# A change to a kernel

A Trainium2 kernel in Tile. Each change is traced through the code before it is run; then its result is given, and at the end why.

## The inputs

From the reference program:

~~~python
kernel_name = 'mk_perceiver_d1_seqx_r2_40a6de'
~~~

The reference program's inputs, by name, type and shape:

~~~text
x: float32 [4, 128, 512]
ctx_1024: float32 [4, 2048, 512]
L0_xattn_Wq: float32 [512, 512]
L0_xattn_bq: float32 [512]
L0_xattn_Wk: float32 [512, 512]
L0_xattn_bk: float32 [512]
L0_xattn_Wv: float32 [512, 512]
L0_xattn_bv: float32 [512]
L0_xattn_Wo: float32 [512, 512]
L0_xattn_bo: float32 [512]
L0_attn_Wq: float32 [512, 512]
L0_attn_Wk: float32 [512, 512]
L0_attn_Wv: float32 [512, 512]
L0_attn_Eq: float32 [129, 32]
L0_attn_Ek: float32 [129, 32]
L0_attn_Ev: float32 [129, 32]
L0_ffn_Wq: float32 [512, 512]
L0_ffn_bq: float32 [512]
L0_ffn_Wk: float32 [512, 512]
L0_ffn_bk: float32 [512]
L0_ffn_Wv: float32 [512, 512]
L0_ffn_bv: float32 [512]
L0_ffn_Wp: float32 [512, 512]
L0_ffn_bp: float32 [512]
L0_ffn_Wr: float32 [15, 512]
L0_ffn_br: float32 [15]
L0_ffn_Ws: float32 [2, 512]
L0_ffn_bs: float32 [2]
L0_ffn_temperature: float32 [16, 1, 1]
L0_ffn_query_embedding: float32 [16, 1, 32]
~~~

## The kernel

This version passes the check below.

~~~python
import math
from contextlib import ExitStack
import concourse.bass as bass
import concourse.tile as tile
from concourse import mybir
from concourse.masks import make_identity
from concourse._compat import with_exitstack
F32 = mybir.dt.float32
AF = mybir.ActivationFunctionType
ALU = mybir.AluOpType
AX = mybir.AxisListType
@with_exitstack
def perceiver_layer(ctx: ExitStack, tc: tile.TileContext, a: dict, out: bass.AP):
    nc = tc.nc
    P = 128
    B, T, D = a["x"].shape
    H = 16
    HD = D // H
    C = D // P
    NH = P // HD
    NK = a["ctxT"].shape[0]
    NF = H * B
    NR = a["attn_Ek"].shape[0]
    MAXD = (NR - 1) // 2
    SCALE = 1.0 / math.sqrt(HD)
    PSUM = bass.MemoryType.PSUM
    const = ctx.enter_context(tc.tile_pool(name="const", bufs=1))
    wpool = ctx.enter_context(tc.tile_pool(name="w", bufs=3))
    xpool = ctx.enter_context(tc.tile_pool(name="x", bufs=1))
    tpool = ctx.enter_context(tc.tile_pool(name="xT", bufs=1))
    tmp = ctx.enter_context(tc.tile_pool(name="tmp", bufs=2))
    small = ctx.enter_context(tc.tile_pool(name="small", bufs=2))
    dram = ctx.enter_context(tc.tile_pool(name="dram", bufs=1, space=bass.MemoryType.DRAM))
    def load_w(name, eng):
        w = wpool.tile([P, C, D], F32, tag="w", name=f"w_{name}")
        eng.dma_start(out=w, in_=a[name].rearrange("(c p) o -> p c o", p=P))
        return w
    def load_const(name, shape, src, pool=const):
        t = pool.tile(shape, F32, tag=name, name=name)
        nc.gpsimd.dma_start(out=t, in_=src)
        return t
    def load_row(name, n, pool=const):
        return load_const(f"row_{name}", [P, n], a[name].partition_broadcast(P), pool)
    s1 = ctx.enter_context(ExitStack())
    ctp = s1.enter_context(tc.tile_pool(name="s1_ct", bufs=3))
    cts = {}
    def load_ctx(n):
        cts[n] = ctp.tile([P, C, B * T], F32, tag="ct", name=f"ct{n}")
        return cts[n]
    wk = wpool.tile([P, C, D], F32, tag="w", name="w_xattn_Wk")
    load_ctx(0)
    for k in range(C):
        nc.sync.dma_start(out=cts[0][:, k, :], in_=a["ctxT"][0, :, k, :])
        nc.scalar.dma_start(out=wk[:, k, :], in_=a["xattn_Wk"][k * P : (k + 1) * P, :])
    bk = load_const("bk", [P, C], a["xattn_bk"])
    bq = load_const("bq", [P, C], a["xattn_bq"])
    x1 = xpool.tile([P, B, D], F32, tag="x", name="x1")
    for b in range(B):
        nc.sync.dma_start(out=x1[:, b, :], in_=a["x"][b])
    wq = load_w("xattn_Wq", nc.scalar)
    wv = load_w("xattn_Wv", nc.sync)
    bv_row = load_row("xattn_bv", D)
    nc.sync.dma_start(out=load_ctx(1), in_=a["ctxT"][1])
    ident = const.tile([P, P], F32, tag="ident", name="ident")
    make_identity(nc, ident)
    eps = const.tile([P, 1], F32, tag="eps", name="eps")
    nc.gpsimd.memset(eps, 1e-5)
    bo_row = load_row("xattn_bo", D)
    fbk = load_const("fbk", [P, C], a["ffn_bk"])
    temp = load_row("ffn_temperature", H)
    es, es_last = {}, {}
    for n in ("Ek", "Eq", "Ev"):
        es[n] = const.tile([NR - 1, HD], F32, tag=n, name=f"e_{n}")
        nc.gpsimd.dma_start(out=es[n], in_=a[f"attn_{n}"][0 : NR - 1, :])
        es_last[n] = const.tile([1, HD], F32, tag=f"{n}_last", name=f"e_{n}_last")
        nc.gpsimd.dma_start(out=es_last[n], in_=a[f"attn_{n}"][NR - 1 : NR, :])
    sp = const.tile([P, H], F32, tag="sp", name="sp")
    def softplus():
        spa = small.tile([P, H], F32, tag="spa", name="spa")
        nc.vector.tensor_scalar_mul(spa, temp, -1.0)
        nc.vector.tensor_tensor(spa, spa, temp, ALU.max)
        nc.scalar.activation(spa, spa, AF.Exp, scale=-1.0)
        nc.vector.tensor_scalar_add(spa, spa, 1.0)
        nc.scalar.activation(spa, spa, AF.Ln)
        nc.vector.tensor_scalar_max(sp, temp, 0.0)
        nc.vector.tensor_tensor(sp, sp, spa, ALU.add)
    NG4 = NH
    WS = 2 * T + NG4
    tabk = const.tile([P, 2 * T], F32, tag="tabk", name="tabk")
    tabq = const.tile([P, 2 * T], F32, tag="tabq", name="tabq")
    pos = const.tile([P, T], F32, tag="pos", name="pos")
    ev_dram = dram.tile([2 * T, HD], F32, tag="ev_dram", name="ev_dram")
    pos_dram = dram.tile([1, 2 * T], F32, tag="pos_dram", name="pos_dram")
    def relative_tables(rel, bank):
        sel = {}
        for rev in (True, False):
            lo, hi = T - 1 - MAXD + NG4 - 1, T - 1 + MAXD + NG4 - 1
            s = rel.tile([NR - 1, WS], F32, tag=f"sel{rev}", name=f"sel{rev}")
            e = rel.tile([1, WS], F32, tag=f"sel_last{rev}", name=f"sel_last{rev}")
            nc.gpsimd.memset(s, 0.0)
            nc.gpsimd.affine_select(
                out=s,
                in_=s,
                compare_op=ALU.not_equal,
                fill=1.0,
                base=-hi if rev else lo,
                pattern=[[1 if rev else -1, WS]],
                channel_multiplier=1,
            )
            nc.gpsimd.memset(e, 0.0)
            first, last = slice(0, lo + 1), slice(hi, WS)
            nc.gpsimd.memset(s[0:1, last if rev else first], 1.0)
            nc.gpsimd.memset(e[:, first if rev else last], 1.0)
            sel[rev] = s, e
        ones = rel.tile([HD, 1], F32, tag="ones", name="ones")
        nc.gpsimd.memset(ones, 1.0)
        flip = rel.tile([P, T], F32, tag="flip", name="flip")
        nc.gpsimd.memset(flip, 0.0)
        nc.gpsimd.affine_select(
            out=flip,
            in_=flip,
            compare_op=ALU.not_equal,
            fill=1.0,
            base=1 - T,
            pattern=[[1, T]],
            channel_multiplier=1,
        )
        yield
        def table(name, rev):
            ps = bank(f"t{name}{rev}")[0:HD, 0:WS]
            nc.tensor.matmul(ps, lhsT=es[name], rhs=sel[rev][0], start=True, stop=False)
            nc.tensor.matmul(ps, lhsT=es_last[name], rhs=sel[rev][1], start=False, stop=True)
            return ps
        for tab, name, rev in ((tabq, "Eq", False), (tabk, "Ek", True)):
            ps = table(name, rev)
            for g in range(NG4):
                at = NG4 - 1 - g
                nc.scalar.copy(tab[g * HD : (g + 1) * HD, :], ps[:, at : at + 2 * T])
        ekf = rel.tile([HD, 2 * T], F32, tag="ekf", name="ekf")
        nc.scalar.copy(ekf, table("Ek", False)[:, NG4 - 1 : NG4 - 1 + 2 * T])
        nc.gpsimd.tensor_tensor(ekf, ekf, tabq[0:HD, :], ALU.mult)
        for k in range(2):
            ps = bank(f"tev{k}")[:, 0:HD]
            cols = slice(NG4 - 1 + k * P, NG4 - 1 + (k + 1) * P)
            nc.tensor.matmul(ps, lhsT=sel[True][0][:, cols], rhs=es["Ev"], start=True, stop=False)
            nc.tensor.matmul(ps, lhsT=sel[True][1][:, cols], rhs=es_last["Ev"], start=False, stop=True)
            evs = rel.tile([P, HD], F32, tag=f"evs{k}", name=f"evs{k}")
            nc.scalar.copy(evs, ps)
            nc.sync.dma_start(out=ev_dram[k * P : (k + 1) * P, :], in_=evs)
        yield
        ps = bank("pps")
        nc.tensor.matmul(ps[0:1, 0 : 2 * T], lhsT=ones, rhs=ekf, start=True, stop=True)
        prow = rel.tile([1, 2 * T], F32, tag="prow", name="prow")
        nc.scalar.copy(prow, ps[0:1, 0 : 2 * T])
        nc.sync.dma_start(out=pos_dram, in_=prow)
        posr = rel.tile([P, T], F32, tag="posr", name="posr")
        nc.sync.dma_start(out=posr, in_=bass.AP(pos_dram.tensor, pos_dram.offset, [[1, P], [1, T]]))
        yield
        ps = bank("pflip")[:, 0:T]
        nc.tensor.matmul(ps, lhsT=posr, rhs=flip, start=True, stop=True)
        nc.scalar.copy(pos, ps)
        yield
    def layernorm_T(xt, pool, n):
        st = small.tile([P, B, 6], F32, tag="st", name=f"st{n}")
        mv = small.tile([P, B, 2], F32, tag="mv", name=f"mv{n}")
        for b in range(B):
            nc.vector.bn_stats(st[:, b, :], xt[:, b, :])
            nc.vector.bn_aggr(mv[:, b, :], st[:, b, :])
        rstd = small.tile([P, B], F32, tag="rstd", name=f"rstd{n}")
        nc.scalar.activation(rstd, mv[:, :, 1], AF.Sqrt, bias=eps)
        nc.vector.reciprocal(rstd, rstd)
        xT = tpool.tile([P, C, B * T], F32, tag="xT", name=f"xT{n}")
        for b in range(B):
            xn = tmp.tile([P, D], F32, tag="xn", name=f"xn{n}_{b}")
            nc.vector.tensor_scalar(
                xn, xt[:, b, :], mv[:, b, 0:1], rstd[:, b : b + 1], ALU.subtract, ALU.mult
            )
            transpose_to(xT[:, :, b * T : (b + 1) * T], xn, pool, f"xT{n}_{b}")
        return xT
    def transpose_to(dst, src, pool, n):
        ps = pool.tile([P, C * P], F32, tag="ps", name=f"ps_{n}")
        for c in range(C):
            nc.tensor.transpose(ps[:, c * P : (c + 1) * P], src[:, c * P : (c + 1) * P], ident)
        nc.scalar.copy(dst, ps.rearrange("p (c t) -> p c t", c=C))
    def project_T(ps, w, src, c):
        for k in range(C):
            nc.tensor.matmul(
                ps, lhsT=w[:, k, c * P : (c + 1) * P], rhs=src[:, k, :], start=(k == 0), stop=(k == C - 1)
            )
    def project(ps, w, src, b):
        for k in range(C):
            nc.tensor.matmul(
                ps, lhsT=src[:, k, b * T : (b + 1) * T], rhs=w[:, k, :], start=(k == 0), stop=(k == C - 1)
            )
    with s1:
        big = s1.enter_context(tc.tile_pool(name="s1", bufs=1))
        ktp = s1.enter_context(tc.tile_pool(name="s1_kt", bufs=4))
        vp = s1.enter_context(tc.tile_pool(name="s1_v", bufs=9))
        sc = s1.enter_context(tc.tile_pool(name="s1_sc", bufs=10))
        red = s1.enter_context(tc.tile_pool(name="s1_red", bufs=1))
        ps_g = s1.enter_context(tc.tile_pool(name="s1_ps", bufs=2, space=PSUM))
        ps_s = s1.enter_context(tc.tile_pool(name="s1_ps_s", bufs=1, space=PSUM))
        ps_o = s1.enter_context(tc.tile_pool(name="s1_ps_o", bufs=1, space=PSUM))
        ps_m = s1.enter_context(tc.tile_pool(name="s1_ps_m", bufs=1, space=PSUM))
        s1.enter_context(tc.manual_schedule())
        def bank(n):
            return ps_g.tile([P, 512], F32, tag="ps", name=f"ps_{n}")
        def banks(n):
            return ps_s.tile([P, NH, B * T], F32, tag="pss", name=f"ps4_{n}")
        HALF = NH * B * T // 2
        stat = ps_m.tile([P, 4, T], F32, tag="stat", name="stat")
        kT, v, sg, pss, mxs, sms, zs = {}, {}, {}, {}, {}, {}, {}
        def keys(n, c):
            ps = bank(f"k{n}_{c}")
            project_T(ps, wk, cts[n], c)
            keys_out(n, c, ps)
        def keys_out(n, c, ps):
            kT[n, c] = ktp.tile([P, B * T], F32, tag="kT", name=f"kT{n}_{c}")
            nc.scalar.activation(kT[n, c], ps, AF.Identity, bias=bk[:, c : c + 1])
        def values(n, b):
            v[n, b] = vp.tile([P, D], F32, tag="v", name=f"v{n}_{b}")
            ps = bank(f"v{n}_{b}")
            project(ps, wv, cts[n], b)
            nc.scalar.copy(v[n, b], ps)
            nc.gpsimd.tensor_tensor(v[n, b], v[n, b], bv_row, ALU.add)
        def scores(n, c):
            ps = banks(f"s{n}_{c}")
            for b in range(B):
                cols = slice(b * T, (b + 1) * T)
                for i in range(NH):
                    rows = slice(i * HD, (i + 1) * HD)
                    nc.tensor.matmul(
                        ps[:, i, cols], lhsT=kT[n, c][rows, cols], rhs=qT[rows, c, cols], start=True, stop=True
                    )
            pss[n, c] = ps.rearrange("p i f -> p (i f)")
            sg[n, c] = sc.tile([P, NH * B * T], F32, tag="sg", name=f"sg{n}_{c}")
            nc.scalar.copy(sg[n, c], pss[n, c])
        def largest(n, c):
            lo, hi = pss[n, c][:, 0:HALF], pss[n, c][:, HALF:]
            if c == 0:
                mxs[n] = red.tile([P, HALF], F32, tag="mx", name=f"mx{n}")
                nc.vector.tensor_tensor(mxs[n], sg[n, c][:, 0:HALF], hi, ALU.max)
            else:
                nc.vector.tensor_tensor(mxs[n], mxs[n], lo, ALU.max)
                nc.vector.tensor_tensor(mxs[n], mxs[n], hi, ALU.max)
        def fold_tail(eng, t, out, op):
            w = HALF // 2
            while w > T:
                eng.tensor_tensor(t[:, 0:w], t[:, 0:w], t[:, w : 2 * w], op)
                w //= 2
            eng.tensor_tensor(out, t[:, 0:w], t[:, w : 2 * w], op)
        def largest_tail(n):
            fold_tail(nc.vector, mxs[n], stat[:, n % 2, :], ALU.max)
        def over(n, c, row, op):
            g = sg[n, c].rearrange("p (f q) -> p f q", q=T)
            nc.vector.tensor_tensor(g, g, stat[:, row, :].unsqueeze(1).to_broadcast([P, NH * B, T]), op)
        def shifted(n, c):
            over(n, c, n % 2, ALU.subtract)
        def scaled(n, c):
            over(n, c, 2 + n % 2, ALU.mult)
        def exponentials_of(n, c):
            nc.scalar.activation(sg[n, c], sg[n, c], AF.Exp, scale=SCALE)
        def fold(eng, t, g, first):
            if first:
                eng.tensor_tensor(t, g[:, 0:HALF], g[:, HALF:], ALU.add)
            else:
                eng.tensor_tensor(t, t, g[:, 0:HALF], ALU.add)
                eng.tensor_tensor(t, t, g[:, HALF:], ALU.add)
        def total(n, c):
            if c == 0:
                sms[n] = red.tile([P, HALF], F32, tag="sm", name=f"sm{n}")
            fold(nc.gpsimd, sms[n], sg[n, c], c == 0)
        def total_tail(eng, n):
            zs[n] = small.tile([P, T], F32, tag="z", name=f"z{n}")
            fold_tail(eng, sms[n], zs[n], ALU.add)
        def inverse(n):
            nc.vector.reciprocal(stat[:, 2 + n % 2, :], zs[n])
        pso = {}
        def attend(n, c):
            pso[n, c] = ps = ps_o.tile([P, B * T], F32, tag="pso", name=f"pso{n}_{c}")
            for b in range(B):
                for i in range(NH):
                    h = c * NH + i
                    f = i * B + b
                    nc.tensor.matmul(
                        ps[i * HD : (i + 1) * HD, b * T : (b + 1) * T],
                        lhsT=v[n, b][:, h * HD : (h + 1) * HD],
                        rhs=sg[n, c][:, f * T : (f + 1) * T],
                        start=True,
                        stop=True,
                    )
        def accumulate(n, c):
            if n == 0:
                nc.vector.tensor_copy(acc[:, c, :], pso[n, c])
            else:
                nc.vector.tensor_tensor(acc[:, c, :], pso[n, c], acc[:, c, :], ALU.add)
        ps = banks("k0")
        for k in range(C):
            for c in range(C):
                nc.tensor.matmul(
                    ps[:, c, :],
                    lhsT=wk[:, k, c * P : (c + 1) * P],
                    rhs=cts[0][:, k, :],
                    start=(k == 0),
                    stop=(k == C - 1),
                )
        xT = layernorm_T(x1, ps_g, 0)
        for c in range(C):
            keys_out(0, c, ps[:, c, :])
        qT = big.tile([P, C, B * T], F32, tag="qT", name="qT")
        for c in range(C):
            ps = bank(f"q{c}")
            project_T(ps, wq, xT, c)
            nc.scalar.activation(qT[:, c, :], ps, AF.Identity, bias=bq[:, c : c + 1])
        wo = load_w("xattn_Wo", nc.scalar)
        acc = tpool.tile([P, C, B * T], F32, tag="xT", name="acc")
        for b in range(B):
            nc.gpsimd.tensor_tensor(x1[:, b, :], x1[:, b, :], bo_row, ALU.add)
        done = None
        for n in range(NK):
            if 0 < n < NK - 1:
                nc.sync.dma_start(out=load_ctx(n + 1), in_=a["ctxT"][n + 1])
            for c in range(C):
                if n:
                    keys(n, c)
                    if done:
                        attend(*done)
                    if c == 0:
                        largest_tail(n - 1)
                    shifted(n - 1, c)
                    exponentials_of(n - 1, c)
                    total(n - 1, c)
                    if c == C - 1:
                        total_tail(nc.gpsimd, n - 1)
                if n != 1:
                    values(max(n - 1, 0), c)
                scores(n, c)
                if n >= 2:
                    if c == 0:
                        inverse(n - 2)
                    scaled(n - 2, c)
                    if done:
                        accumulate(*done)
                    done = n - 2, c
                largest(n, c)
            if n == 1:
                softplus()
        m, n = NK - 2, NK - 1
        tables = relative_tables(big, bank)
        next(tables)
        attend(*done)
        accumulate(*done)
        largest_tail(n)
        for c in range(C):
            values(n, c)
            shifted(n, c)
            exponentials_of(n, c)
            if c < C // 2:
                total(n, c)
            if c == 0:
                inverse(m)
                inv = small.tile([P, T], F32, tag="inv", name="inv")
                nc.scalar.copy(inv, stat[:, 2 + m % 2, :])
        scaled(m, 0)
        attend(m, 0)
        accumulate(m, 0)
        for c in (1, 2):
            g = sg[m, c].rearrange("p (f q) -> p f q", q=T)
            nc.gpsimd.tensor_tensor(g, g, inv.unsqueeze(1).to_broadcast([P, NH * B, T]), ALU.mult)
        sm = red.tile([P, HALF], F32, tag="mx", name="sm_last")
        for c in range(C // 2, C):
            fold(nc.vector, sm, sg[n, c], c == C // 2)
        nc.vector.tensor_tensor(sms[n], sms[n], sm, ALU.add)
        total_tail(nc.vector, n)
        inverse(n)
        next(tables)
        out_ps = banks("out")
        def project_out(k):
            for b in range(B):
                nc.tensor.matmul(
                    out_ps[:, b, :],
                    lhsT=acc[:, k, b * T : (b + 1) * T],
                    rhs=wo[:, k, :],
                    start=(k == 0),
                    stop=(k == C - 1),
                )
        scaled(n, 0)
        attend(m, 1)
        accumulate(m, 1)
        attend(n, 0)
        scaled(n, 1)
        next(tables)
        accumulate(n, 0)
        scaled(n, 2)
        attend(m, 2)
        accumulate(m, 2)
        attend(n, 1)
        project_out(0)
        accumulate(n, 1)
        scaled(m, 3)
        scaled(n, 3)
        attend(n, 2)
        project_out(1)
        accumulate(n, 2)
        attend(m, 3)
        accumulate(m, 3)
        attend(n, 3)
        project_out(2)
        accumulate(n, 3)
        project_out(3)
        next(tables)
        for b in range(B):
            nc.vector.tensor_tensor(x1[:, b, :], out_ps[:, b, :], x1[:, b, :], ALU.add)
    awq = load_w("attn_Wq", nc.sync)
    awk = load_w("attn_Wk", nc.sync)
    awv = load_w("attn_Wv", nc.sync)
    with ExitStack() as s2:
        big = s2.enter_context(tc.tile_pool(name="s2", bufs=1))
        one = s2.enter_context(tc.tile_pool(name="s2_one", bufs=1))
        ps1 = s2.enter_context(tc.tile_pool(name="s2_ps", bufs=4, space=PSUM))
        ps4 = s2.enter_context(tc.tile_pool(name="s2_ps4", bufs=1, space=PSUM))
        def bank(n):
            return ps1.tile([P, 512], F32, tag="ps", name=f"s2_{n}")
        def banks(n):
            return ps4.tile([P, 4, 512], F32, tag="ps4", name=f"s2_{n}")
        NJ = T // NG4
        z = big.tile([P, NJ, NG4, NF], F32, tag="z", name="z")
        nc.gpsimd.memset(z, 0.0)
        ev_win = big.tile([P, T, HD], F32, tag="ev", name="ev_win")
        nc.sync.dma_start(
            out=ev_win.rearrange("p j d -> p (j d)"),
            in_=bass.AP(ev_dram.tensor, ev_dram.offset, [[HD, P], [1, T * HD]]),
        )
        HV = HD + 1
        v = one.tile([P, B, H, HV], F32, tag="v", name="v2")
        nc.gpsimd.memset(v[:, :, :, HD:HV], 1.0)
        def spread(src):
            for g in range(NG4):
                for i in range(NH):
                    from_ = src[i * HD : (i + 1) * HD].rearrange("p c (b j g) -> p g j c b", b=B, g=NG4)
                    to = z[g * HD : (g + 1) * HD].rearrange("p j g (c i b) -> p g i j c b", i=NH, b=B)
                    (nc.scalar.copy if i % 2 else nc.vector.tensor_copy)(to[:, g, i], from_[:, g])
        def by_position(tab, n, evacuate):
            for j in range(0, NJ, 2):
                ps = bank(f"{n}{j}")
                for k in range(2):
                    s = T - 1 - NG4 * (j + k)
                    nc.tensor.matmul(
                        ps[:, k * 256 : (k + 1) * 256],
                        lhsT=tab[:, s : s + T],
                        rhs=z[:, j + k].rearrange("p g f -> p (g f)"),
                        start=True,
                        stop=True,
                    )
                evacuate(slice(NG4 * j, NG4 * (j + 2)), ps.rearrange("p (l f) -> p f l", f=NF))
        xT = layernorm_T(x1, ps1, 1)
        qT = one.tile([P, C, B * T], F32, tag="qT", name="qT2")
        kT = one.tile([P, C, B * T], F32, tag="kT", name="kT2")
        for c in range(C):
            ps = bank(f"q{c}")
            project_T(ps, awq, xT, c)
            (nc.scalar.copy if c % 2 else nc.vector.tensor_copy)(qT[:, c, :], ps)
        spread(qT)
        for c in range(C):
            ps = bank(f"k{c}")
            project_T(ps, awk, xT, c)
            (nc.scalar.copy if c % 2 else nc.vector.tensor_copy)(kT[:, c, :], ps)
        rk = big.tile([P, NF, T], F32, tag="rk", name="rk")
        lg = big.tile([P, NF, T], F32, tag="lg", name="lg")
        def evacuate_rk(ls, ps):
            (nc.scalar.copy if ls.start % 16 else nc.vector.tensor_copy)(rk[:, :, ls], ps)
        def evacuate_lg(ms, ps):
            nc.vector.tensor_tensor(
                lg[:, :, ms], ps, pos[:, ms].unsqueeze(1).to_broadcast([P, NF, 2 * NG4]), ALU.add
            )
        by_position(tabk, "rk", evacuate_rk)
        spread(kT)
        for b in range(B):
            ps = bank(f"v{b}")
            project(ps, awv, xT, b)
            nc.scalar.copy(v[:, b, :, 0:HD], ps.rearrange("p (h d) -> p h d", d=HD))
        by_position(tabq, "lg", evacuate_lg)
        eT = big.tile([P, NF, T], F32, tag="z", name="eT2")
        nm = one.tile([P, NF], F32, tag="nm", name="nm2")
        for c in range(C):
            ps = banks(f"l{c}")
            for b in range(B):
                cols = slice(b * T, (b + 1) * T)
                for i in range(NH):
                    rows = slice(i * HD, (i + 1) * HD)
                    nc.tensor.matmul(
                        ps[:, i, cols],
                        lhsT=qT[rows, c, cols],
                        rhs=kT[rows, c, cols],
                        start=(b == 0),
                        stop=False,
                        skip_group_check=True,
                    )
            for i in range(NH):
                h = c * NH + i
                fs = slice(h * B, (h + 1) * B)
                for b in range(B):
                    nc.tensor.matmul(
                        ps[:, i, b * T : (b + 1) * T],
                        lhsT=rk[:, h * B + b, :],
                        rhs=ident,
                        start=False,
                        stop=True,
                        skip_group_check=True,
                    )
                nc.vector.tensor_tensor(
                    lg[:, fs, :], ps[:, i].rearrange("p (b m) -> p b m", b=B), lg[:, fs, :], ALU.add
                )
                nc.vector.tensor_reduce(nm[:, fs], lg[:, fs, :], axis=AX.X, op=ALU.max)
                nc.vector.tensor_scalar_mul(nm[:, fs], nm[:, fs], -SCALE)
                for f in range(fs.start, fs.stop):
                    nc.scalar.activation(
                        lg[:, f, :], lg[:, f, :], AF.Exp, bias=nm[:, f : f + 1], scale=SCALE
                    )
                pt = bank(f"t{h}")
                for b in range(B):
                    nc.tensor.transpose(pt[:, b * T : (b + 1) * T], lg[:, h * B + b, :], ident)
                (nc.scalar.copy if i % 2 else nc.vector.tensor_copy)(
                    eT[:, fs, :], pt.rearrange("p (b l) -> p b l", b=B)
                )
        oev = one.tile([P, C, B, T], F32, tag="qT", name="oev")
        NJ8 = 8
        for j0 in range(0, NJ, NJ8):
            ps = banks(f"e{j0}").rearrange("p n (k x) -> p (n k) x", k=2)
            for j in range(NJ8):
                l0 = NG4 * (j0 + j)
                nc.tensor.matmul(
                    ps[:, j],
                    lhsT=ev_win[:, T - NG4 - l0 : T - l0, :].rearrange("p g d -> p (g d)"),
                    rhs=eT[:, :, l0 : l0 + NG4].rearrange("p f g -> p g f"),
                    start=True,
                    stop=True,
                )
            for g in range(NG4):
                rows = slice((NG4 - 1 - g) * HD, (NG4 - g) * HD)
                from_ = ps[rows].rearrange("p j (g c i b) -> p g i c b j", g=NG4, i=NH, b=B)
                for i in range(NH):
                    to = oev[i * HD : (i + 1) * HD].rearrange("p c b (j g) -> p g c b j", g=NG4)
                    (nc.scalar.copy if i % 2 else nc.vector.tensor_copy)(
                        to[:, g, :, :, j0 : j0 + NJ8], from_[:, g, i]
                    )
        o = one.tile([P, B, D], F32, tag="kT", name="o2")
        rs = one.tile([P, B, H], F32, tag="rs", name="rs2")
        H2 = H // 2
        for b in range(B):
            for n in range(2):
                ps = bank(f"o{b}{n}")[:, 0 : H2 * HV].rearrange("p (h d) -> p h d", d=HV)
                for j in range(H2):
                    h = n * H2 + j
                    nc.tensor.matmul(
                        ps[:, j, :],
                        lhsT=eT[:, h * B + b, :],
                        rhs=v[:, b, h, :],
                        start=(j == 0),
                        stop=False,
                        skip_group_check=True,
                    )
                for k in range(2):
                    nc.tensor.matmul(
                        ps[:, k * NH : (k + 1) * NH, 0:HD],
                        lhsT=oev[:, 2 * n + k, b, :],
                        rhs=ident,
                        start=False,
                        stop=True,
                        skip_group_check=True,
                    )
                hs = slice(n * H2, (n + 1) * H2)
                nc.vector.reciprocal(rs[:, b, hs], ps[:, :, HD])
                nc.vector.tensor_tensor(
                    o[:, b, hs.start * HD : hs.stop * HD].rearrange("p (h d) -> p h d", d=HD),
                    ps[:, :, 0:HD],
                    rs[:, b, hs].unsqueeze(2).to_broadcast([P, H2, HD]),
                    ALU.mult,
                )
            nc.vector.tensor_tensor(x1[:, b, :], x1[:, b, :], o[:, b, :], ALU.add)
    fwq = load_w("ffn_WqT", nc.sync)
    fwk = load_w("ffn_WkT", nc.sync)
    fwv = load_w("ffn_WvT", nc.sync)
    fwp = load_w("ffn_WpT", nc.sync)
    with ExitStack() as s3:
        big = s3.enter_context(tc.tile_pool(name="s3", bufs=2))
        one = s3.enter_context(tc.tile_pool(name="s3_one", bufs=1))
        psp = s3.enter_context(tc.tile_pool(name="s3_ps", bufs=8, space=PSUM))
        def bank(n):
            return psp.tile([P, 512], F32, tag="ps", name=f"s3_{n}")
        fbq_row = load_row("ffn_bq", D, one)
        fbv_row = load_row("ffn_bv", D, one)
        fbp_row = load_row("ffn_bp", D, one)
        qe_row = load_row("ffn_query_embedding", D, one)
        brs_row = load_row("ffn_brs", H + 1, one)
        wrs = load_const("wrs", [P, C, H + 1], a["ffn_Wrs"], one)
        xT = layernorm_T(x1, psp, 2)
        for b in range(B):
            nc.gpsimd.tensor_tensor(x1[:, b, :], x1[:, b, :], fbp_row, ALU.add)
        q = one.tile([P, B, D], F32, tag="q", name="q3")
        ss = one.tile([P, B, H], F32, tag="ss", name="ss3")
        for b in range(B):
            ps = bank(f"q{b}")
            project(ps, fwq, xT, b)
            nc.vector.tensor_tensor(q[:, b, :], ps, fbq_row, ALU.add)
            sq = tmp.tile([P, D], F32, tag="xn", name=f"sq{b}")
            nc.scalar.activation(sq, q[:, b, :], AF.Square)
            nc.vector.tensor_reduce(ss[:, b, :], sq.rearrange("p (h d) -> p h d", d=HD), axis=AX.X, op=ALU.add)
        nc.scalar.activation(ss, ss, AF.Sqrt)
        nc.vector.reciprocal(ss, ss)
        qT = one.tile([P, C, B * T], F32, tag="qT", name="qT3")
        spb = sp.unsqueeze(2).to_broadcast([P, H, HD])
        for b in range(B):
            qb = q[:, b, :]
            heads = qb.rearrange("p (h d) -> p h d", d=HD)
            nc.vector.tensor_tensor(heads, heads, ss[:, b, :].unsqueeze(2).to_broadcast([P, H, HD]), ALU.mult)
            nc.vector.tensor_tensor(qb, qb, qe_row, ALU.add)
            nc.vector.tensor_tensor(heads, heads, spb, ALU.mult)
            transpose_to(qT[:, :, b * T : (b + 1) * T], qb, psp, f"qT3_{b}")
        kT = one.tile([P, C, B * T], F32, tag="kT", name="kT3")
        for c in range(C):
            ps = bank(f"k{c}")
            project_T(ps, fwk, xT, c)
            nc.scalar.activation(kT[:, c, :], ps, AF.Identity, bias=fbk[:, c : c + 1])
        v = one.tile([P, B, D], F32, tag="v", name="v3")
        for b in range(B):
            ps = bank(f"v{b}")
            project(ps, fwv, xT, b)
            nc.vector.tensor_tensor(v[:, b, :], ps, fbv_row, ALU.add)
        e = big.tile([P, NF, T], F32, tag="big", name="e3")
        eT = big.tile([P, NF, T], F32, tag="big", name="eT3")
        nm = one.tile([P, NF], F32, tag="nm", name="nm3")
        rs = one.tile([P, NF], F32, tag="rs", name="rs3")
        for h in range(H):
            c, i = divmod(h, NH)
            rows = slice(i * HD, (i + 1) * HD)
            fs = slice(h * B, (h + 1) * B)
            ps = bank(f"l{h}")
            for b in range(B):
                cols = slice(b * T, (b + 1) * T)
                nc.tensor.matmul(
                    ps[:, cols], lhsT=qT[rows, c, cols], rhs=kT[rows, c, cols], start=True, stop=True
                )
            exponentials(
                nc, e[:, fs, :], ps.rearrange("p (b k) -> p b k", b=B), nm[:, fs], rs[:, fs], SCALE
            )
        for h in range(H):
            fs = slice(h * B, (h + 1) * B)
            ps = bank(f"t{h}")
            for b in range(B):
                nc.tensor.transpose(ps[:, b * T : (b + 1) * T], e[:, h * B + b, :], ident)
            (nc.scalar.copy if h % 2 else nc.vector.tensor_copy)(
                eT[:, fs, :], ps.rearrange("p (b l) -> p b l", b=B)
            )
        nc.vector.reciprocal(rs, rs)
        o = one.tile([P, B, D], F32, tag="o", name="o3")
        oT = one.tile([P, C, B * T], F32, tag="oT", name="oT3")
        for b in range(B):
            ps = bank(f"o{b}")
            for h in range(H):
                cols = slice(h * HD, (h + 1) * HD)
                nc.tensor.matmul(ps[:, cols], lhsT=eT[:, h * B + b, :], rhs=v[:, b, cols], start=True, stop=True)
            nc.vector.tensor_tensor(
                o[:, b, :].rearrange("p (h d) -> p h d", d=HD),
                ps.rearrange("p (h d) -> p h d", d=HD),
                rs.rearrange("p (h b) -> p b h", b=B)[:, b, :].unsqueeze(2).to_broadcast([P, H, HD]),
                ALU.mult,
            )
            transpose_to(oT[:, :, b * T : (b + 1) * T], o[:, b, :], psp, f"oT3_{b}")
        NG = H - 1
        g = one.tile([P, B, H + 1], F32, tag="g", name="g")
        ps = bank("g")
        for b in range(B):
            for k in range(C):
                nc.tensor.matmul(
                    ps[:, b * (H + 1) : (b + 1) * (H + 1)],
                    lhsT=oT[:, k, b * T : (b + 1) * T],
                    rhs=wrs[:, k, :],
                    start=(k == 0),
                    stop=(k == C - 1),
                )
        nc.vector.tensor_tensor(
            g,
            ps[:, 0 : B * (H + 1)].rearrange("p (b g) -> p b g", b=B),
            brs_row.unsqueeze(1).to_broadcast([P, B, H + 1]),
            ALU.add,
        )
        gs = []
        for n, cols in (("r", slice(0, NG)), ("s", slice(NG, NG + 2))):
            part = g[:, :, cols]
            w = cols.stop - cols.start
            m = one.tile([P, B], F32, tag=f"gm{n}", name=f"gm{n}")
            z = one.tile([P, B], F32, tag=f"gz{n}", name=f"gz{n}")
            nc.vector.tensor_reduce(m, part, axis=AX.X, op=ALU.max)
            nc.vector.tensor_tensor(part, part, m.unsqueeze(2).to_broadcast([P, B, w]), ALU.subtract)
            nc.scalar.activation(part, part, AF.Exp)
            nc.vector.tensor_reduce(z, part, axis=AX.X, op=ALU.add)
            nc.vector.reciprocal(z, z)
            nc.vector.tensor_tensor(part, part, z.unsqueeze(2).to_broadcast([P, B, w]), ALU.mult)
            gs.append(part)
        top = one.tile([P, B, 8], F32, tag="top", name="top")
        for b in range(B):
            nc.vector.max(top[:, b, :], gs[0][:, b, :])
        gate = one.tile([P, B], F32, tag="gate", name="gate")
        both = one.tile([P, B], F32, tag="both", name="both")
        nc.vector.tensor_reduce(gate, top[:, :, 0:3], axis=AX.X, op=ALU.add)
        nc.vector.tensor_reduce(both, gs[1], axis=AX.X, op=ALU.add)
        nc.vector.tensor_scalar(gate, gate, 3.0, 2.0, ALU.mult, ALU.mult)
        nc.vector.tensor_tensor(gate, gate, gs[1][:, :, 1], ALU.mult)
        nc.vector.tensor_scalar_mul(both, both, 2.0)
        nc.vector.tensor_tensor(both, both, gs[1][:, :, 0], ALU.mult)
        nc.vector.tensor_tensor(gate, gate, both, ALU.add)
        for b in range(B):
            ps = bank(f"y{b}")
            project(ps, fwp, oT, b)
            y = tmp.tile([P, D], F32, tag="xn", name=f"y{b}")
            nc.vector.scalar_tensor_tensor(
                y, in0=ps, scalar=gate[:, b : b + 1], in1=x1[:, b, :], op0=ALU.mult, op1=ALU.add
            )
            nc.sync.dma_start(out=out[b], in_=y)
def exponentials(nc, e, logits, nm, rs, scale):
    nc.vector.tensor_reduce(nm, logits, axis=AX.X, op=ALU.max)
    nc.vector.tensor_scalar_mul(nm, nm, -scale)
    for b in range(e.shape[1]):
        nc.scalar.activation(
            e[:, b, :],
            logits[:, b, :],
            AF.Exp,
            bias=nm[:, b : b + 1],
            scale=scale,
            accum_out=rs[:, b : b + 1],
        )
def kernel(**inputs):
    import numpy as np
    import concourse.bacc as bacc
    from concourse.bass_utils import run_bass_kernel_spmd
    i = {n: np.asarray(v) for n, v in inputs.items()}
    P = 128
    def chunks(v):
        return np.swapaxes(v.reshape(v.shape[0] // P, P, *v.shape[1:]), 0, 1)
    ctx = i["ctx_1024"]
    nb, nk, d = ctx.shape
    sent = {
        "x": i["x"],
        "ctxT": ctx.reshape(nb, nk // P, P, d // P, P).transpose(1, 4, 3, 0, 2).reshape(nk // P, P, d // P, nb * P),
        "ffn_Wrs": chunks(np.concatenate([i["L0_ffn_Wr"], i["L0_ffn_Ws"]]).T),
        "ffn_brs": np.concatenate([i["L0_ffn_br"], i["L0_ffn_bs"]]),
        "ffn_temperature": i["L0_ffn_temperature"].reshape(-1),
        "ffn_query_embedding": i["L0_ffn_query_embedding"].reshape(-1),
    }
    for n in ("xattn_bq", "xattn_bk", "ffn_bk"):
        sent[n] = chunks(i[f"L0_{n}"])
    for n in ("Wq", "Wk", "Wv", "Wp"):
        sent[f"ffn_{n}T"] = i[f"L0_ffn_{n}"].T
    for n in (
        "xattn_Wq", "xattn_Wk", "xattn_Wv", "xattn_Wo", "xattn_bv", "xattn_bo",
        "attn_Wq", "attn_Wk", "attn_Wv", "attn_Eq", "attn_Ek", "attn_Ev",
        "ffn_bq", "ffn_bv", "ffn_bp",
    ):
        sent[n] = i[f"L0_{n}"]
    nc = bacc.Bacc("TRN2", target_bir_lowering=False, num_devices=1)
    arrays, args = {}, {}
    for n, v in sent.items():
        arrays[f"in_{n}"] = v = np.ascontiguousarray(v)
        args[n] = nc.dram_tensor(f"in_{n}", v.shape, mybir.dt.from_np(v.dtype), kind="ExternalInput").ap()
    out = nc.dram_tensor("out_0", i["x"].shape, F32, kind="ExternalOutput").ap()
    with tile.TileContext(nc) as tc:
        perceiver_layer(tc, args, out)
    r = run_bass_kernel_spmd(nc, [arrays], core_ids=[0])
    return r.results[0]["out_0"]
~~~

## The check

Each version is built for the chip and then run in the instruction-level simulator with its race detector on. The run must end, and the outputs must be finite and agree with the reference within bounds. A version can fail by a data race, a semaphore race, a deadlock, NaN or inf, wrong values, a read of memory that it has not written, or a refusal by the build. The simulator fills memory that was never written with NaN and refuses most reads of bytes that still belong to an earlier tile. Tile gives a tile its slot at its first write; tiles of one tag take their slots in the order in which the code first writes them, while other ready work may be reordered; a deadlock over slots is found when the kernel is built.

## Change 1, to the kernel above

~~~diff
--- before.py
+++ after.py
@@ -160,22 +160,26 @@
         nc.tensor.matmul(ps, lhsT=posr, rhs=flip, start=True, stop=True)
         nc.scalar.copy(pos, ps)
         yield
-    def layernorm_T(xt, pool, n):
+    def layernorm_T(xt, pool, n, src=None):
         st = small.tile([P, B, 6], F32, tag="st", name=f"st{n}")
         mv = small.tile([P, B, 2], F32, tag="mv", name=f"mv{n}")
-        for b in range(B):
-            nc.vector.bn_stats(st[:, b, :], xt[:, b, :])
-            nc.vector.bn_aggr(mv[:, b, :], st[:, b, :])
         rstd = small.tile([P, B], F32, tag="rstd", name=f"rstd{n}")
-        nc.scalar.activation(rstd, mv[:, :, 1], AF.Sqrt, bias=eps)
-        nc.vector.reciprocal(rstd, rstd)
         xT = tpool.tile([P, C, B * T], F32, tag="xT", name=f"xT{n}")
-        for b in range(B):
-            xn = tmp.tile([P, D], F32, tag="xn", name=f"xn{n}_{b}")
-            nc.vector.tensor_scalar(
-                xn, xt[:, b, :], mv[:, b, 0:1], rstd[:, b : b + 1], ALU.subtract, ALU.mult
-            )
-            transpose_to(xT[:, :, b * T : (b + 1) * T], xn, pool, f"xT{n}_{b}")
+        for b in range(B + 1):
+            if b < B:
+                nc.vector.bn_stats(st[:, b, :], (xt if src is None else src)[:, b, :])
+                nc.vector.bn_aggr(mv[:, b, :], st[:, b, :])
+                nc.scalar.activation(rstd[:, b : b + 1], mv[:, b, 1:2], AF.Sqrt, bias=eps)
+                if src is not None:
+                    nc.scalar.copy(xt[:, b, :], src[:, b, :])
+            if b:
+                a = b - 1
+                nc.vector.reciprocal(rstd[:, a:b], rstd[:, a:b])
+                xn = tmp.tile([P, D], F32, tag="xn", name=f"xn{n}_{a}")
+                nc.vector.tensor_scalar(
+                    xn, xt[:, a, :], mv[:, a, 0:1], rstd[:, a:b], ALU.subtract, ALU.mult
+                )
+                transpose_to(xT[:, :, a * T : b * T], xn, pool, f"xT{n}_{a}")
         return xT
     def transpose_to(dst, src, pool, n):
         ps = pool.tile([P, C * P], F32, tag="ps", name=f"ps_{n}")
@@ -234,7 +238,8 @@
                     )
             pss[n, c] = ps.rearrange("p i f -> p (i f)")
             sg[n, c] = sc.tile([P, NH * B * T], F32, tag="sg", name=f"sg{n}_{c}")
-            nc.scalar.copy(sg[n, c], pss[n, c])
+            for half in (slice(0, HALF), slice(HALF, None)):
+                nc.scalar.copy(sg[n, c][:, half], pss[n, c][:, half])
         def largest(n, c):
             lo, hi = pss[n, c][:, 0:HALF], pss[n, c][:, HALF:]
             if c == 0:
@@ -276,8 +281,10 @@
         def inverse(n):
             nc.vector.reciprocal(stat[:, 2 + n % 2, :], zs[n])
         pso = {}
-        def attend(n, c):
-            pso[n, c] = ps = ps_o.tile([P, B * T], F32, tag="pso", name=f"pso{n}_{c}")
+        def attend(n, c, ps=None, onto=False):
+            if ps is None:
+                ps = ps_o.tile([P, B * T], F32, tag="pso", name=f"pso{n}_{c}")
+            pso[n, c] = ps
             for b in range(B):
                 for i in range(NH):
                     h = c * NH + i
@@ -286,8 +293,9 @@
                         ps[i * HD : (i + 1) * HD, b * T : (b + 1) * T],
                         lhsT=v[n, b][:, h * HD : (h + 1) * HD],
                         rhs=sg[n, c][:, f * T : (f + 1) * T],
-                        start=True,
+                        start=(b == 0 and not onto),
                         stop=True,
+                        skip_group_check=True,
                     )
         def accumulate(n, c):
             if n == 0:
@@ -312,6 +320,7 @@
             ps = bank(f"q{c}")
             project_T(ps, wq, xT, c)
             nc.scalar.activation(qT[:, c, :], ps, AF.Identity, bias=bq[:, c : c + 1])
+        softplus()
         wo = load_w("xattn_Wo", nc.scalar)
         acc = tpool.tile([P, C, B * T], F32, tag="xT", name="acc")
         for b in range(B):
@@ -328,13 +337,17 @@
                     if c == 0:
                         largest_tail(n - 1)
                     shifted(n - 1, c)
-                    exponentials_of(n - 1, c)
-                    total(n - 1, c)
-                    if c == C - 1:
-                        total_tail(nc.gpsimd, n - 1)
+                    if n > 1:
+                        exponentials_of(n - 1, c)
+                        total(n - 1, c)
                 if n != 1:
                     values(max(n - 1, 0), c)
                 scores(n, c)
+                if n == 1:
+                    exponentials_of(0, c)
+                    total(0, c)
+                if n and c == C - 1:
+                    total_tail(nc.gpsimd, n - 1)
                 if n >= 2:
                     if c == 0:
                         inverse(n - 2)
@@ -343,74 +356,84 @@
                         accumulate(*done)
                     done = n - 2, c
                 largest(n, c)
-            if n == 1:
-                softplus()
         m, n = NK - 2, NK - 1
         tables = relative_tables(big, bank)
-        next(tables)
         attend(*done)
         accumulate(*done)
         largest_tail(n)
-        for c in range(C):
-            values(n, c)
-            shifted(n, c)
-            exponentials_of(n, c)
-            if c < C // 2:
-                total(n, c)
-            if c == 0:
-                inverse(m)
-                inv = small.tile([P, T], F32, tag="inv", name="inv")
-                nc.scalar.copy(inv, stat[:, 2 + m % 2, :])
-        scaled(m, 0)
-        attend(m, 0)
-        accumulate(m, 0)
-        for c in (1, 2):
-            g = sg[m, c].rearrange("p (f q) -> p f q", q=T)
-            nc.gpsimd.tensor_tensor(g, g, inv.unsqueeze(1).to_broadcast([P, NH * B, T]), ALU.mult)
-        sm = red.tile([P, HALF], F32, tag="mx", name="sm_last")
+        values(n, 0)
+        values(n, 1)
+        shifted(n, 0)
+        exponentials_of(n, 0)
+        total(n, 0)
+        inverse(m)
+        values(n, 2)
+        shifted(n, 1)
+        exponentials_of(n, 1)
+        total(n, 1)
+        values(n, 3)
+        total_tail(nc.gpsimd, n)
+        shifted(n, 2)
+        exponentials_of(n, 2)
+        shifted(n, 3)
+        exponentials_of(n, 3)
+        next(tables)
+        next(tables)
+        ps_sum = bank("sum")
         for c in range(C // 2, C):
-            fold(nc.vector, sm, sg[n, c], c == C // 2)
-        nc.vector.tensor_tensor(sms[n], sms[n], sm, ALU.add)
-        total_tail(nc.vector, n)
+            for k in range(NH):
+                nc.tensor.matmul(
+                    ps_sum,
+                    lhsT=ident,
+                    rhs=sg[n, c][:, k * B * T : (k + 1) * B * T],
+                    start=(c == C // 2 and k == 0),
+                    stop=(c == C - 1 and k == NH - 1),
+                )
+            if c == C // 2:
+                scaled(m, 0)
+                attend(m, 0)
+        scaled(m, 1)
+        attend(m, 1, bank("m1"))
+        scaled(m, 2)
+        zp = small.tile([P, T], F32, tag="z", name="zp")
+        nc.vector.tensor_reduce(zp, ps_sum.rearrange("p (b q) -> p q b", b=B), axis=AX.X, op=ALU.add)
+        nc.vector.tensor_tensor(zs[n], zs[n], zp, ALU.add)
         inverse(n)
-        next(tables)
+        attend(m, 2, bank("m2"))
         out_ps = banks("out")
+        for b in range(B):
+            nc.tensor.matmul(out_ps[:, b, :], lhsT=ident, rhs=x1[:, b, :], start=True, stop=False)
         def project_out(k):
             for b in range(B):
                 nc.tensor.matmul(
                     out_ps[:, b, :],
                     lhsT=acc[:, k, b * T : (b + 1) * T],
                     rhs=wo[:, k, :],
-                    start=(k == 0),
+                    start=False,
                     stop=(k == C - 1),
                 )
         scaled(n, 0)
-        attend(m, 1)
-        accumulate(m, 1)
-        attend(n, 0)
+        attend(n, 0, pso[m, 0], True)
+        next(tables)
         scaled(n, 1)
-        next(tables)
+        attend(n, 1, pso[m, 1], True)
         accumulate(n, 0)
+        project_out(0)
         scaled(n, 2)
-        attend(m, 2)
-        accumulate(m, 2)
-        attend(n, 1)
-        project_out(0)
+        attend(n, 2, pso[m, 2], True)
         accumulate(n, 1)
         scaled(m, 3)
+        attend(m, 3)
+        project_out(1)
         scaled(n, 3)
-        attend(n, 2)
-        project_out(1)
+        attend(n, 3, pso[m, 3], True)
         accumulate(n, 2)
-        attend(m, 3)
-        accumulate(m, 3)
-        attend(n, 3)
+        accumulate(n, 3)
         project_out(2)
-        accumulate(n, 3)
+        next(tables)
+        nc.scalar.activation(small.tile([P, 1], F32, tag="rt", name="rt"), eps, AF.Sqrt)
         project_out(3)
-        next(tables)
-        for b in range(B):
-            nc.vector.tensor_tensor(x1[:, b, :], out_ps[:, b, :], x1[:, b, :], ALU.add)
+        xT = layernorm_T(x1, ps_g, 1, out_ps)
     awq = load_w("attn_Wq", nc.sync)
     awk = load_w("attn_Wk", nc.sync)
     awv = load_w("attn_Wv", nc.sync)
@@ -453,7 +476,6 @@
                         stop=True,
                     )
                 evacuate(slice(NG4 * j, NG4 * (j + 2)), ps.rearrange("p (l f) -> p f l", f=NF))
-        xT = layernorm_T(x1, ps1, 1)
         qT = one.tile([P, C, B * T], F32, tag="qT", name="qT2")
         kT = one.tile([P, C, B * T], F32, tag="kT", name="kT2")
         for c in range(C):
~~~

### Trace

1. Hunks in order. `layernorm_T` is pipelined per batch and gains `src`. `scores` copies `pss` to `sg` in two halves. `attend` takes an optional PSUM tile and `onto`, with start on `b == 0` only. `softplus()` moves ahead of the loop. At n = 1 the exponentials and totals move after `scores`. The s1 tail is rewritten: `ps_sum`, `m1` and `m2` come from tag "ps" of `ps_g`, `zp` from tag "z", x1 is seeded into `out_ps`, and the four `next(tables)` calls move. The second layernorm moves into s1 and reads `out_ps`.

2. Sizes. The `[P, 512]` key banks and `out_ps[:, b, :]` fit B = 4, T = 128, D = 512, H = 16, HD = 32, C = 4, NH = 4, HALF = 1024. PSUM in s1 is `ps_g` 2 banks, `ps_s` 4, `ps_o` 1 and `ps_m` 1, which makes 8. No pool grows, so PSUM is exactly full as before.

3. `attend` flags. For b = 0 each i writes rows `i*32..i*32+31`, one quadrant, with start set. The Trainium skill's PSUM page says that a first matmul clears the bits over the bank in the quadrants written. Trips b = 1, 2, 3 have start False on fresh columns with clear bits, so they overwrite. With `onto` every bit is set, so the products add. The value is pso[m,c] + pso[n,c], and a single `accumulate(n, c)` adds it to `acc`; the dropped `accumulate(m, c)` calls are thereby covered.

4. Is the denominator of the last block whole? `total(n, 0)` and `total(n, 1)` fill `sms[n]`, and `total_tail(nc.gpsimd, n)` writes `zs[n]`. `ps_sum` adds c = 2 and 3, four 512-column blocks each, through `ident`; start is set on the first of 8 and stop on the last. `"p (b q) -> p q b"` sums over b into `[P, T]`. `scaled(n, 2)` and `scaled(n, 3)` come later in the code, so the sums read unscaled exponentials. `zp` is the next "z" tile after `zs[m]` and `zs[n]`; `inverse(m)` has already read `zs[m]`, so a slot is available.

5. The n = 1 move: `shifted(0, c)` still precedes `exponentials_of(0, c)`, and `total(0, c)` follows it. `total_tail` runs at c = 3 for each n ≥ 1, after that c's total. `inverse(n - 2)` comes an iteration later. Consistent.

6. `out_ps`: `lhsT=ident, rhs=x1[:, b, :], start=True` seeds each of four banks, and `project_out` then adds with start False. x1 already holds `bo_row`. No group shares a bank with another. The seed goes through the PE, so the bits are set.

7. Layernorm from PSUM: `bn_stats` takes one PSUM input, and ACT copies it to x1 before `tensor_scalar` reads `xt[:, a, :]` one trip later. Trip b = 0 makes stats 0, trips 1 to 3 make stats b and normalize b-1, and trip 4 normalizes 3. `rstd[:, a:b]` is one column. The local `a` hides the dict only within that function, which does not use it. The new `xT` shares tag "xT" with `acc`; `project_out(3)` is the last reader of `acc` and comes first.

8. The tail's `ps_o` slot: `attend(m, 0)` takes it, `attend(n, 0, pso[m, 0], True)` adds to it, and `accumulate(n, 0)` reads it. `attend(m, 3)` comes after that, and `accumulate(n, 3)` ends it. In order.

9. Tag "ps", two slots. The generator's stages: the first `next` builds the selectors; the second uses the `t...` and `tev...` banks, each copied out at once; the third writes `bank("pps")`; the fourth writes `bank("pflip")`. The first two calls are adjacent and finish before `ps_sum = bank("sum")`.

10. From there, `sum` holds one slot and `attend(m, 1, bank("m1"))` writes the other. `tensor_reduce(zp, ps_sum...)` is the last reader of `sum`, so `attend(m, 2, bank("m2"))` gets that slot. Both slots now hold m1 and m2. Who frees them? m1 is last read by `accumulate(n, 1)` and m2 by `accumulate(n, 2)`.

11. Next in the code: `scaled(n, 0)`, `attend(n, 0, pso[m, 0], True)`, then `next(tables)`. This third stage does `ps = bank("pps")` and a matmul into `ps[0:1, 0 : 2 * T]`. It is the first write of a third tile with two slots, both held. `attend(n, 1, pso[m, 1], True)` and `accumulate(n, 1)` stand after it, and `attend(n, 2, ...)` and `accumulate(n, 2)` later still.

12. Could reordering close it? If the PE may take `attend(n, 1)` ahead of the `pps` matmul, `accumulate(n, 1)` frees m1 and all goes on: nothing in `attend(n, 1)` needs `pps`. But this stretch is under `s1.enter_context(tc.manual_schedule())`, whose definition is not printed. Its name and the hand interleaving indicate the written order. Then the `pps` matmul stands on TensorE before `attend(n, 1)`, which must run before `accumulate(n, 1)` can release m1: a cycle. TensorE's skill page keeps matmuls in program order, so one emitted ahead of `attend(n, 1)` with that wait would never be passed.

13. Does the old code rely on reordering inside this context? Its `pps` came when no "ps" tile was live, and each `pso` was accumulated before the next `attend`. `wo` is loaded after `wq`'s last use. `fwp`, the fourth "w" load of the last group with three slots, does need later releases, but it stands outside the manual context. So the passing code gives no case of a later release rescuing an earlier first write here.

14. Remaining: `pflip` comes after `accumulate(n, 2)`, with slots free. The `rt` tile is only written. `softplus` reads `temp`, loaded earlier, and writes `sp`, read in s3. No unwritten read.

15. Weighing: values, bits and operands close. The one serious point is `pps` needing a "ps" slot while m1 and m2 hold both until later PE and DVE work. With written order kept under `manual_schedule`, the build would find a slot deadlock; if ready work may pass, the version would be correct. The first reading is the likelier.

Verdict before the run: it deadlocks (chance of passing: 27 in 100).

### Result

The version deadlocked.

~~~text
DeadlockException: Deadlock detected!
Tile w_attn_Wv_4412 (needed by I-4413, InstDMACopy from kernel.py::36) is waiting for a slot of tag 'w' of pool 'w' (bufs=3); all of that tag's slots are held by w_attn_Wk_4410, w_attn_Wq_4408, w_xattn_Wo_276.
Tile ps_pps_4240 (needed by I-4241, InstMatmult from kernel.py::152) is waiting for a slot of tag 'ps' of pool 's1_ps' (bufs=2); all of that tag's slots are held by ps_m1_4179, ps_m2_4201.
If the tiles on a line above must be live at the same time, raise bufs= for their tag or give some of them another tag.
  line 789, in kernel: with tile.TileContext(nc) as tc:
~~~

## Trying a fix

Step 11 found this fault: `ps_pps_4240` waits for tag 'ps' of pool 's1_ps' (bufs=2), held by `ps_m1_4179` and `ps_m2_4201`. The `w_attn_Wv_4412` line follows, since `project_out` cannot finish with `w_xattn_Wo_276`. The third stage has to come after `accumulate(n, 1)`.

~~~diff
--- before.py
+++ after.py
@@ -415,5 +415,4 @@
         scaled(n, 0)
         attend(n, 0, pso[m, 0], True)
-        next(tables)
         scaled(n, 1)
         attend(n, 1, pso[m, 1], True)
@@ -423,4 +422,5 @@
         attend(n, 2, pso[m, 2], True)
         accumulate(n, 1)
+        next(tables)
         scaled(m, 3)
         attend(m, 3)
~~~

`accumulate(n, 1)` is the last reader of m1, so `pps` can take its slot. All that `accumulate(n, 1)` needs now precedes `pps` on TensorE. `pflip` still follows both the third stage and `accumulate(n, 2)`, so `posr` is written and a slot is free. No tile or byte is added. The remaining risk is a fault in the moved layernorm or the accumulation flags that the deadlock hid; steps 3, 6 and 7 make that unlikely. Chance of passing: 87 in 100.

The patched version passed the check.

The run confirms that moving the call cures the deadlock and that no second fault was hidden behind it; the patched version was not run on a chip. "The third stage has to come after `accumulate(n, 1)`" is too strong: before `ps_sum = bank("sum")` both slots can also come free. The patch keeps the rest of the change as it was and moves only this call.

## Why change 1 failed

A tile's first write must find a slot whose last reader does not itself stand behind that write. The rule comes from the message and from the written order inside `tc.manual_schedule()`. Before the change no "ps" tile was live at `pps`, which protected these lines.

The stop comes while the build orders instructions, so no program exists and nothing reaches a chip.

The trace in hindsight. The forecast of a deadlock was right. Steps 10 and 11 decided it. Step 11 has one slip of order: `attend(n, 2, ...)` is written before `accumulate(n, 1)`, not later than it; both still stand after the `pps` matmul, so the verdict is untouched. Step 12 rested partly on a guess, since the definition of `manual_schedule` is not printed; the result settles that doubt for this place, because `attend(n, 1)` was not taken ahead of the `pps` matmul. The wait on tag "w" for `awv` was not foreseen, but it follows from the stuck tail. The trace named no second fault, and the patched version passed with the rest of the change in place.

To carry over. When a change keeps PSUM tiles open across later steps under a manual schedule, count the live tiles of that tag at each first write in written order, generator stages included, and check that a slot is free there or that, for at least one of the slots, the last reader of its tile is written before that first write.
